# A change to a kernel

A Trainium2 kernel in raw Bass. Each change is traced through the code before it is run; then its result is given, and at the end why.

## The inputs

From the reference program:

~~~python
kernel_name = 'mk_recurrent_d2_jaxref_r8_782e93'
~~~

The reference program's inputs, by name, type and shape:

~~~text
L0_attn_x: float32 [8, 512, 128]
L0_attn_Wq: float32 [128, 128]
L0_attn_bq: float32 [128]
L0_attn_Wk: float32 [128, 128]
L0_attn_bk: float32 [128]
L0_attn_Wv: float32 [128, 128]
L0_attn_bv: float32 [128]
L0_attn_Wf: float32 [128, 128]
L0_attn_bf: float32 [128]
L0_ffn_centroids: float32 [64, 128]
L0_ffn_expert_biases: float32 [64]
L0_ffn_Ws_up: float32 [128, 64]
L0_ffn_Ws_down: float32 [64, 128]
L0_ffn_W_up: float32 [64, 128, 64]
L0_ffn_W_down: float32 [64, 64, 128]
L1_attn_W: float32 [512, 128]
L1_attn_b: float32 [512]
L1_attn_ln_w: float32 [128]
L1_attn_ln_b: float32 [128]
L1_ffn_router_w: float32 [8, 128]
L1_ffn_w1: float32 [8, 128, 512]
L1_ffn_w2: float32 [8, 512, 128]
~~~

## The kernel

This version passes the check below. Parts that the changes do not touch are left out, as marked.

~~~python
import numpy as np
import concourse.bass as bass
from concourse import mybir
from contextlib import ExitStack
ALU = mybir.AluOpType
ACT = mybir.ActivationFunctionType
AX = mybir.AxisListType
F32 = mybir.dt.float32
BF16 = mybir.dt.bfloat16
F16 = mybir.dt.float16
P = 128
D = 128
BATCH, SEQ = 8, 512
NTOK = BATCH * SEQ
TOK = 512
TILES = TOK // P
PASSES = BATCH // 2
CH, DH = 16, 8
GT = 32
NG = P // GT
KT = CH * GT // P
SCALE = 8.0
LN_EPS = 1e-5
E0, K0 = 64, 8
E1, K1 = 8, 2
CAPACITY = int(1.25 * NTOK * K1 / E1) + 1
UNITS = 32
WS = 64.0
QS = 16.0
MS = 1024.0
MS_TWICE = float(np.full(2, MS, np.float16).view(np.float32)[0])
ROWS = 4 * DH
ZROWS = ROWS + 1
KROWS = ZROWS + 2
BROWS = 2 * 32 + 1
class Stage:
    def __init__(self, i, p):
        self.i, self.p = i, p
    def at(self, per, k):
        return self.i * (2 * per) + (self.p * per + k)
    def own(self, per, k):
        return self.i * per + k
    def next(self):
        return Stage(self.i, 1) if self.p == 0 else Stage(self.i + 1, 0)
    def tokens(self):
        return bass.ds(self.i * (2 * TOK) + self.p * TOK, TOK)
    def first(self):
        return isinstance(self.i, int) and self.i == 0 and self.p == 0
    def last(self):
        return isinstance(self.i, int) and self.i == PASSES - 1 and self.p == 1
    def ending(self):
        return isinstance(self.i, int) and self.i == PASSES - 1
    def after_next(self):
        return Stage(self.i + 1, self.p)
def passes(eng, body):
    body(0)
    with eng.Fori(1, PASSES - 1) as i:
        body(i)
    body(PASSES - 1)
def apart(eng):
    eng.nop(nofuse=True)
def attention_phase(nc, io, scratch, ident, identh, consts_ready, sel, sel_built):
    with ExitStack() as ctx:
        def sb(name, shape, dt=F32):
            return ctx.enter_context(nc.sbuf_tensor(name, shape, dt))
        def sem(name):
            return ctx.enter_context(nc.semaphore(name))
# ... lines 68 to 72 left out
        onerows = sb("a_onerows", [BROWS, P], BF16)
        bv = sb("a_bv", [P, KT, DH])
        cent = sb("a_cent", [P, E0])
        ebias = sb("a_ebias", [P, E0])
        xin = [sb(f"a_xin{p}", [P, TILES, D]) for p in range(2)]
        xn = [sb(f"a_xn{p}", [P, TILES, D]) for p in range(2)]
        stats = sb("a_stats", [P, TILES, 6])
        meanvar = sb("a_meanvar", [P, TILES, 2])
        rstd = sb("a_rstd", [P, TILES, 1])
        vareps = sb("a_vareps", [P, TILES, 1])
        cvareps = sb("a_cvareps", [P, 1])
        neghalf = sb("a_neghalf", [P, TILES])
        xnT = sb("a_xnT", [P, TOK])
        xh = sb("a_xh", [P, TOK], F16)
        xl = sb("a_xl", [P, TOK], F16)
        full = [sb(f"a_{n}32", [P, TOK]) for n in "qk"]
        parts = [sb(f"a_{n}parts", [P, 2, TOK], F16) for n in "qk"]
        wscaled = [sb(f"a_ws{n}", [P, D]) for n in "qk"]
        stack = [[sb(f"a_{n}stack{p}", [KROWS, KT, NG, TILES, P], F16) for p in range(2)] for n in "qk"]
        vtmp = sb("a_vtmp", [P, TOK // GT, KT, DH])
        vst = [sb(f"a_vst{p}", [P, TOK // GT, KT, 32]) for p in range(2)]
        probs = sb("a_probs", [P, 2, NG, 512])
        mx = [sb(f"a_mx{p}", [P, KT, NG]) for p in range(2)]
        zeros = sb("a_zeros", [P, TOK])
        mneg = sb("a_mneg", [P, 2, KT, NG], F16)
        mT = sb("a_mT", [P, GT], F16)
        oT = sb("a_oT", [P, CH, 32])
        rden = sb("a_rden", [P, CH, 1])
        ctx_sb = sb("a_ctx", [P, D])
        res = sb("a_res", [P, D])
        xkeep = sb("a_xkeep", [P, TILES, D])
        cstats = sb("a_cstats", [P, 6])
        cmv = sb("a_cmv", [P, 2])
        crstd = sb("a_crstd", [P, 1])
# ... lines 107 to 119 left out
        cw = sb("a_cw", [P, TILES, E0])
        cwhl = sb("a_cwhl", [P, TILES, 2, E0], F16)
        cwT = sb("a_cwT", [P, TOK], F16)
        score = ctx.enter_context(nc.psum_tensor("a_score", [P, 2, 512], F32))
        mxps = ctx.enter_context(nc.psum_tensor("a_mxps", [P, 2, 2, 512], F32))
        ops = ctx.enter_context(nc.psum_tensor("a_ops", [P, 512], F32))
        misc = ctx.enter_context(nc.psum_tensor("a_misc", [P, 512], F32))
        misch = misc[:].bitcast(F16)
        w_in = sem("a_w_in")
        x_in = [sem(f"a_x_in{p}") for p in range(2)]
# ... lines 130 to 132 left out
        misc_full, misc_free = sem("a_misc_full"), sem("a_misc_free")
        first_part, split, xsplit = sem("a_first_part"), sem("a_split"), sem("a_xsplit")
        x_out = sem("a_x_out")
        qk_in = [sem(f"a_qk_in{p}") for p in range(2)]
        parts_out = [sem(f"a_{x}parts_out") for x in "qk"]
        small = sem("a_small")
        init = [sem(f"a_init{p}") for p in range(2)]
        b_in, b_parts, first_in = sem("a_b_in"), sem("a_b_parts"), sem("a_first_in")
        qk_w_in, w_scaled = sem("a_qk_w_in"), sem("a_w_scaled")
        vinit = [sem(f"a_vinit{p}") for p in range(2)]
        v_ready = sem("a_v_ready")
        score_full, exp_done = sem("a_score_full"), sem("a_exp_done")
        mx_full, mx_done = sem("a_mx_full"), sem("a_mx_done")
        mneg_done, mT_done = sem("a_mneg_done"), sem("a_mT_done")
# ... lines 147 to 156 left out
        W_LOADS = 2 + 1 + NG + 2
        STACK_LOADS = 2 * 2
        STORES = (4, 2)
        EARLY = ("xnT", "q", "k")
        MID = ["V", "logits", "cn3p", "sTp", "xnT", "cn0", "q", "k", "cn1", "cwT", "cn2"]
        FIRST = ["cwTp" if x == "cn3p" else x for x in MID if x != "sTp"]
        SIXTH = [x for x in MID if x not in EARLY]
        START = [("xnT", 0), ("q", 0), ("k", 0), ("V", 0), ("logits", 0), ("xnT", 1), ("q", 1), ("k", 1)]
        LAST = ["cn3p", "sTp", "cn0", "cn1", "cn2", "cn3", "sT"]
        OFFSET = len(START) + len(FIRST) - len(MID)
        def misc_use(s, name):
            if isinstance(s, str):
                return START.index((name, int(s[-1])))
            if s.first():
                return len(START) + FIRST.index(name)
            if s.last():
                return OFFSET + len(MID) * (BATCH - 2) + len(SIXTH) + LAST.index(name)
            return s.at(len(MID), OFFSET + (SIXTH if s.ending() else MID).index(name))
        SLOTS = {(0, 2): ["V"], (0, 3): ["logits"], (1, 0): ["cn3p"], (1, 1): ["sTp"], (1, 3): ["xnT"],
                 (2, 0): ["cn0"], (2, 1): ["q"], (2, 2): ["k"], (2, 3): ["cn1"], (3, 1): ["cwT"], (3, 3): ["cn2"]}
        def slot(s, tau, kt):
            names = SLOTS.get((tau, kt), [])
            if s.first() and (tau, kt) == (1, 0):
                return ["cwTp"]
            skip = ("sTp",) if s.first() else ()
            if s.ending():
                skip = EARLY + ("V", "logits", "cwT") if s.last() else EARLY
            return [x for x in names if x not in skip]
        def prepared(s, name):
            if name == "cwTp":
                return s
            return s.after_next() if name in EARLY else s.next()
        def mx_pairs(s, tau, kt):
            ahead = tau + 1 if kt == 0 else tau + 2
            js = ((6, 7), (0, 1), (2, 3), (4, 5))[kt]
            if s.last() and ahead > TILES - 1:
                return []
            return [(ahead, j) for j in js]
        def period(f):
            def body(i):
                for p in range(2):
                    for tau in range(TILES):
                        f(Stage(i, p), tau)
            return body
        NONE, SECOND = Stage(0, 0), Stage(0, 1)
        PRE, PRE2 = "pre0", "pre1"
        def stack_load(eng, n, side, a, tiles, done):
            r = 2 * DH * a
            into = stack[side][n.p][r:r + 2 * DH, :, :, tiles].rearrange("r k g n x -> r (k g) (n x)")
            there = scratch["kparts"][n.p] if side else scratch["qparts"][n.p, a]
            eng.dma_start(into, there.rearrange("u j k g x -> (u j) (k g) x")[
                :, :, tiles.start * P:tiles.stop * P]).then_inc(done, 16)
        def first_tile_in(eng, side):
            eng.wait_ge(parts_out[side], 16 * STORES[side])
            for a in range(2):
                stack_load(eng, NONE, side, a, slice(0, 1), first_in)
        def constant_rows(eng, p, side):
            row = stack[side][p][ROWS:KROWS].rearrange("r k g n x -> r (k g n x)").bitcast(F32)
            eng.memset(row, MS_TWICE if side else 0.0).then_inc(init[p], 1)
        def constant_values(eng, p):
            eng.memset(vst[p][:], 0.0).then_inc(vinit[p], 1)
            eng.wait_ge(vinit[p], 1)
            eng.memset(vst[p][:, :, :, DH:DH + 1], 1.0).then_inc(vinit[p], 1)
        block = ctx.enter_context(nc.Block())
        @block.sync
        def _(sp):
            x_t = io["x"].rearrange("(n p) d -> p n d", p=P)
            def load_x(s):
                apart(sp)
                sp.dma_start(xin[s.p][:], x_t[:, bass.ds(s.i * (2 * TILES) + s.p * TILES, TILES), :]
                             ).then_inc(x_in[s.p], 16)
            def parts_to_dram(n, side):
                if not (isinstance(n.i, int) and n.i == 0):
                    sp.wait_ge(qk_in[n.p], n.own(16 * STACK_LOADS, 0))
                    apart(sp)
                sp.wait_ge(split, n.at(2, side + 1))
                apart(sp)
                for a in range(2):
                    for u in range(1 if side else 2):
                        there = scratch["kparts"][n.p, a] if side else scratch["qparts"][n.p, a, u]
                        sp.dma_start(there.rearrange("j k g x -> g (j k) x"), parts[side][:, a, :]
                                     ).then_inc(parts_out[side], 16)
            def stack_in(n, side):
                sp.wait_ge(parts_out[side], n.at(16 * STORES[side], 16 * STORES[side]))
                apart(sp)
                for a in range(2):
                    stack_load(sp, n, side, a, slice(0, TILES), qk_in[n.p])
            def other_tiles_in(side):
                for a in range(2):
                    stack_load(sp, NONE, side, a, slice(1, TILES), qk_in[0])
            def x_parts_out(n):
                sp.wait_ge(xsplit, n.at(2, 2))
                apart(sp)
                sp.dma_start(scratch["xh0"][:, n.tokens()], xh[:]).then_inc(x_out, 16)
                sp.dma_start(scratch["xl0"][:, n.tokens()], xl[:]).then_inc(x_out, 16)
            def max_rows(s, tau):
                where, at = (s if tau < TILES else s.next()), tau % TILES
                sp.wait_ge(mT_done, s.at(TILES, tau + 1))
                apart(sp)
                for q in range(CH // KT):
                    sp.dma_start(stack[0][where.p][ZROWS:KROWS, :, :, at, GT * q:GT * q + GT].rearrange(
                        "a k g t -> a (k g) t"), mT[GT * q:GT * q + GT]).then_inc(m_in, 16)
            def cw_store(s, n, name="cwT"):
                sp.wait_ge(misc_free, misc_use(s, name) + 1)
                apart(sp)
                sp.dma_start(scratch["cw0"][:, n.tokens()], cwT[:]).then_inc(cw_out, 16)
            def s_store(s, name, prev):
                sp.wait_ge(misc_free, misc_use(s, name) + 1)
                apart(sp)
                sp.dma_start(scratch["s0"][:, prev], sT[:]).then_inc(s_out, 16)
# ... lines 267 to 274 left out
            sp.dma_start(ebias[:], io["ebias"].broadcast_to([P, E0])).then_inc(w_in, 16)
            for cq in range(NG):
                sp.dma_start(bv[GT * cq:GT * cq + GT, :, :],
                             io["bv"].rearrange("o (k c j) -> o k c j", c=4, j=DH)[:, :, cq, :]
                             .broadcast_to([GT, KT, DH])).then_inc(w_in, 16)
            parts_to_dram(NONE, 0)
            first_tile_in(sp, 0)
# ... lines 282 to 288 left out
            x_parts_out(SECOND)
            sp.wait_ge(init[0], 2)
            max_rows(NONE, 0)
            def step(s, tau):
# ... lines 293 to 297 left out
                if tau == 0 and more:
                    if not s.first():
                        sp.wait_ge(score_full, s.at(64, 0))
                        apart(sp)
                    else:
                        sp.wait_ge(init[1], 2)
                    stack_in(n, 0)
                if more or tau < TILES - 1:
# ... lines 306 to 325 left out
        def _(pool):
            def inverse_std(n):
                pool.wait_ge(ln_eps, n.at(1, 1))
                pool.tensor_tensor(rstd[:], vareps[:], neghalf[:, 0:TILES].unsqueeze(2), ALU.pow
                                   ).then_inc(ln_rstd, 1)
            def split_low(s, n, side):
                pool.wait_ge(first_part, n.at(2, side + 1))
                if not n.first():
                    pool.wait_ge(parts_out[side], n.at(16 * STORES[side], 0))
                pool.tensor_tensor(parts[side][:, 1, :], full[side][:], parts[side][:, 0, :], ALU.subtract
                                   ).then_inc(split, 1)
            def split_x(s, n):
                pool.wait_ge(misc_free, misc_use(s, "xnT") + 1)
                if not n.first():
                    pool.wait_ge(x_out, n.at(32, 0))
                pool.tensor_tensor(xh[:], xnT[:], zeros[:], ALU.add).then_inc(xsplit, 1)
                pool.wait_ge(xsplit, n.at(2, 1))
                pool.tensor_tensor(xl[:], xnT[:], xh[:], ALU.subtract).then_inc(xsplit, 1)
            def values(s, n):
                pool.wait_ge(misc_free, misc_use(s, "V") + 1)
                if isinstance(s, str):
                    pool.wait_ge(vinit[0], 2)
                elif not s.first():
                    pool.wait_ge(pv_done, s.at(16, 0))
                else:
                    pool.wait_ge(vinit[1], 2)
                pool.tensor_tensor(vst[n.p][:, :, :, 0:DH], vtmp[:],
                                   bv[:].unsqueeze(1).broadcast_to([P, TOK // GT, KT, DH]), ALU.add
                                   ).then_inc(v_ready, 1)
            def router_bias(s, n):
                pool.wait_ge(misc_free, misc_use(s, "logits") + 1)
                pool.tensor_tensor(biased[:], aff[:], ebias[:].unsqueeze(1).broadcast_to([P, TILES, E0]),
                                   ALU.add).then_inc(biased_done, 1)
            def router_weights(s, n):
                pool.wait_ge(dve_r, n.at(5, 5))
                pool.tensor_tensor(cw[:], wsel[:], wrec[:].broadcast_to([P, TILES, E0]), ALU.mult
                                   ).then_inc(pool_r, 1)
                pool.wait_ge(pool_r, n.at(3, 1))
                pool.tensor_tensor(cwhl[:, :, 0, :], cw[:], zeros[:, 0:TILES * E0].rearrange(
                    "p (t e) -> p t e", t=TILES), ALU.add).then_inc(pool_r, 1)
                pool.wait_ge(pool_r, n.at(3, 2))
                pool.tensor_tensor(cwhl[:, :, 1, :], cw[:], cwhl[:, :, 0, :], ALU.subtract).then_inc(pool_r, 1)
            def context(s, tau):
                pool.wait_ge(den_done, s.at(TILES, tau + 1))
                pool.tensor_tensor(ctx_sb[:].rearrange("p (c j) -> p c j", c=CH), oT[:, :, 0:DH],
                                   rden[:].broadcast_to([P, CH, DH]), ALU.mult).then_inc(ctx_done, 1)
                pool.wait_ge(ctx_done, s.at(TILES, tau + 1))
                pool.wait_ge(kept, s.at(1, 1))
                pool.tensor_tensor(res[:], ctx_sb[:], xkeep[:, tau, :], ALU.add).then_inc(res_done, 1)
            def context_norm(s, tau):
                pool.wait_ge(c_eps, s.at(TILES, tau + 1))
                pool.tensor_tensor(crstd[:], cvareps[:], neghalf[:, 0:1], ALU.pow).then_inc(c_rstd, 1)
                if not (s.first() and tau == 0):
                    pool.wait_ge(misc_full, misc_use(s, f"cn{tau - 1}" if tau else "cn3p") + 1)
                pool.wait_ge(c_rstd, s.at(TILES, tau + 1))
                apart(pool)
                pool.tensor_scalar(cn[:], res[:], cmv[:, 0:1], crstd[:], ALU.subtract, ALU.mult
                                   ).then_inc(cn_done, 1)
            pool.wait_ge(small, 2)
            inverse_std(NONE)
            split_low(PRE, NONE, 0)
            split_low(PRE, NONE, 1)
            inverse_std(SECOND)
            split_x(PRE, NONE)
            pool.wait_ge(w_in, 16 * W_LOADS)
            values(PRE, NONE)
            router_bias(PRE, NONE)
            split_low(PRE2, SECOND, 0)
            split_low(PRE2, SECOND, 1)
            split_x(PRE2, SECOND)
            pool.wait_ge(xsplit, 4)
            constant_rows(pool, 1, 0)
            pool.wait_ge(init[1], 1)
            constant_rows(pool, 1, 1)
            pool.wait_ge(init[1], 2)
            constant_values(pool, 1)
            def back(s):
                return Stage(s.i, 0) if s.p else Stage(s.i - 1, 1)
            def keep(s):
                pool.wait_ge(xn_ready, s.at(TILES, TILES))
                if not s.first():
                    pool.wait_ge(res_done, s.at(TILES, 0))
                pool.tensor_tensor(xkeep[:].rearrange("p n d -> p (n d)"), xn[s.p][:].rearrange("p n d -> p (n d)"),
                                   zeros[:], ALU.add).then_inc(kept, 1)
            def step(s, tau):
                n, m, more, further = s.next(), s.after_next(), not s.last(), not s.ending()
                before = (s, tau - 1) if tau else (back(s), TILES - 1)
                if tau == 2 and further:
                    split_x(s, m)
                if not (s.first() and tau == 0):
# ... lines 416 to 439 left out
        def _(act):
            def take(s, name, n):
                if name in ("q", "k"):
                    side = "qk".index(name)
                    act.wait_ge(misc_free, misc_use(s, name) + 1)
                    if not n.first():
# ... lines 446 to 449 left out
                if name == "xnT":
                    if not n.first():
                        act.wait_ge(xsplit, n.at(2, 0))
                    op = act.activation(xnT[:], misc[:], ACT.Copy)
                elif name == "logits":
# ... lines 455 to 483 left out
            def step(s, tau):
                for kt in range(KT):
                    for g in range(NG):
                        act.wait_ge(score_full, s.at(64, 16 * tau + 4 * kt + g + 1))
                        if g == 0 and not (s.first() and 4 * tau + kt < 2):
                            act.wait_ge(pv_done, s.at(16, 4 * tau + kt - 1))
                        act.activation(probs[:, kt % 2, g, :], score[:, g % 2, :], ACT.Exp,
                                       scale=SCALE / (QS * QS)
                                       ).then_inc(exp_done, 1)
                    for name in slot(s, tau, kt):
                        if name != "V":
                            take(s, name, prepared(s, name))
# ... lines 496 to 500 left out
        def _(pe):
            def use(s, name):
                v = misc_use(s, name)
                if not (isinstance(v, int) and v == 0):
                    pe.wait_ge(misc_free, v)
            def fill(s, name, n):
# ... lines 507 to 511 left out
                elif name in ("q", "k"):
                    if name == "q":
                        pe.wait_ge(misc_free, misc_use(s, "xnT") + 1)
                    if not n.first():
                        pe.wait_ge(split, n.at(2, 0))
                    pe.matmul(misc[:], onerows[:], brows[:, "qk".index(name)].rearrange("r n d -> r (n d)"),
                              start=True, stop=False)
                    for t in range(TILES):
                        op = pe.matmul(misc[:, t * P:t * P + P], xnT[:, t * P:t * P + P],
                                       wscaled["qk".index(name)][:], start=False, stop=(t == TILES - 1))
                elif name == "V":
                    op = pe.matmul(misc[:], wv[:], xnT[:], start=True, stop=True)
                elif name == "logits":
                    for t in range(TILES):
                        op = pe.matmul(misc[:, t * E0:t * E0 + E0], xnT[:, t * P:t * P + P], cent[:],
                                       start=True, stop=True)
                elif name in ("cwT", "cwTp"):
                    pe.wait_ge(pool_r, n.at(3, 3))
# ... lines 530 to 537 left out
                else:
                    pe.wait_ge(misc_free, misc_use(s, "cn3p" if name == "sTp" else "cn3") + 1)
                    op = pe.matmul(misc[:], wf[:], cT[:], start=True, stop=True)
                op.then_inc(misc_full, 1)
            def maxima(s, ahead, j):
                where = s if ahead < TILES else s.next()
                at = ahead % TILES
                if j == 0 and at == 0 and ahead:
                    if s.first() and where.p:
                        pe.wait_ge(init[1], 2)
                    pe.wait_ge(qk_in[where.p], where.own(16 * STACK_LOADS, 16 * STACK_LOADS))
                if not (s.first() and 8 * ahead + j < 2):
                    pe.wait_ge(mx_done, s.at(32, 8 * ahead + j - 1))
                qt = j // 2
                for k in range(2):
                    g = 2 * (j % 2) + k
                    op = pe.matmul(mxps[:, j % 2, k, :], stack[0][where.p][0:ZROWS, qt, g, at, :],
                                   stack[1][where.p][0:ZROWS, :, g, at, :], start=True, stop=True)
                op.then_inc(mx_full, 1)
            def scores(s, tau, kt, g):
                if kt == 0 and g == 0:
                    pe.wait_ge(m_in, s.at(64 * TILES, 64 * tau + 64))
                if not (s.first() and 16 * tau + 4 * kt + g < 2):
                    pe.wait_ge(exp_done, s.at(64, 16 * tau + 4 * kt + g - 1))
                pe.matmul(score[:, g % 2, :], stack[1][s.p][0:KROWS, kt, g, tau, :],
                          stack[0][s.p][0:KROWS, :, g, tau, :], start=True, stop=True).then_inc(score_full, 1)
            def weighted(s, tau, kt, half):
                pe.wait_ge(exp_done, s.at(64, 16 * tau + 4 * kt + 4))
                if kt == 0:
                    if tau == 0:
                        pe.wait_ge(v_ready, s.at(1, 1))
                    if not (s.first() and tau == 0):
                        pe.wait_ge(o_out, s.at(TILES, tau))
                for g in range(NG):
                    op = pe.matmul(ops[GT * g:GT * g + GT, :], vst[half][:, tau * NG + g, kt, :],
                                   probs[:, kt % 2, g, :], start=(kt == 0), stop=(kt == KT - 1),
                                   skip_group_check=True)
                op.then_inc(pv_done, 1)
            pe.wait_ge(consts_ready, 4)
            fill(PRE, "xnT", NONE)
            pe.wait_ge(b_parts, 13)
            pe.wait_ge(w_scaled, 2)
            pe.wait_ge(w_in, 16 * W_LOADS)
            for name, second in START[1:]:
                fill((PRE, PRE2)[second], name, (NONE, SECOND)[second])
            pe.wait_ge(init[0], 2)
            pe.wait_ge(first_in, 16 * STACK_LOADS)
            for j in range(8):
# ... lines 586 to 589 left out
            def step(s, tau):
                for kt in range(KT):
                    pairs = mx_pairs(s, tau, kt)
                    scores(s, tau, kt, 0)
# ... lines 594 to 598 left out
                    elif tau:
                        weighted(s, tau - 1, KT - 1, s.p)
                    elif not s.first():
                        weighted(Stage(s.i, 0) if s.p else Stage(s.i - 1, 1), TILES - 1, KT - 1, 1 - s.p)
                    scores(s, tau, kt, 2)
                    if pairs:
# ... lines 605 to 609 left out
            last = Stage(PASSES - 1, 1)
            weighted(last, TILES - 1, KT - 1, 1)
            fill(last, "cn3", last)
            fill(last, "sT", last)
        @block.vector
        def _(dve):
            def statistics(n):
                dve.wait_ge(x_in[n.p], n.own(16, 16))
                for t in range(TILES):
                    dve.bn_stats(stats[:, t, :], xin[n.p][:, t, :]).then_inc(ln_stats, 1)
                dve.wait_ge(ln_stats, n.at(TILES, TILES))
                if not (isinstance(n.i, int) and n.i == 0 and n.p == 0):
                    dve.wait_ge(xn_ready, n.at(TILES, 0))
                apart(dve)
                for t in range(TILES):
                    dve.bn_aggr(meanvar[:, t, :], stats[:, t, :]).then_inc(ln_aggr, 1)
                dve.wait_ge(ln_aggr, n.at(TILES, TILES))
                dve.tensor_scalar(vareps[:], meanvar[:, :, 1:2], LN_EPS, None, ALU.add).then_inc(ln_eps, 1)
            def normalise(n):
                dve.wait_ge(ln_rstd, n.at(1, 1))
                for t in range(TILES):
                    dve.tensor_scalar(xn[n.p][:, t, :], xin[n.p][:, t, :], meanvar[:, t, 0:1], rstd[:, t, :],
                                      ALU.subtract, ALU.mult).then_inc(xn_ready, 1)
            def transpose_values(s, n):
                dve.wait_ge(misc_full, misc_use(s, "V") + 1)
                if not n.first():
                    dve.wait_ge(v_ready, n.at(1, 0))
                dve.transpose(vtmp[:].rearrange("p g k j -> p (g k j)"), misc[:]).then_inc(misc_free, 1)
            def transpose_rows(s, n, side):
                dve.wait_ge(misc_full, misc_use(s, "qk"[side]) + 1)
                if not n.first():
                    dve.wait_ge(split, n.at(2, 0))
                dve.transpose(full[side][:], misc[:]).then_inc(misc_free, 1)
            def maximum(s, ahead, j):
                dve.wait_ge(mx_full, s.at(32, 8 * ahead + j + 1))
                g = 2 * (j % 2)
                dve.tensor_reduce(mx[ahead % 2][:, j // 2, g:g + 2], mxps[:, j % 2, :, :], AX.X, ALU.max
                                  ).then_inc(mx_done, 1)
            def minus_maximum(s, ahead):
                m = mx[ahead % 2][:]
                dve.wait_ge(mx_done, s.at(32, 8 * ahead + 8))
                dve.tensor_scalar(mneg[:, 0], m, -1.0 / MS, None, ALU.mult).then_inc(mneg_done, 1)
                dve.wait_ge(mneg_done, s.at(2 * TILES, 2 * ahead + 1))
                dve.scalar_tensor_tensor(mneg[:, 1], m, -1.0 / MS, mneg[:, 0], ALU.mult, ALU.subtract
                                         ).then_inc(mneg_done, 1)
                dve.wait_ge(mneg_done, s.at(2 * TILES, 2 * ahead + 2))
                if not (s.first() and ahead == 0):
                    dve.wait_ge(m_in, s.at(64 * TILES, 64 * ahead))
                dve.transpose(mT[:], mneg[:].rearrange("p a k g -> p (a k g)")).then_inc(mT_done, 1)
            def context(s, tau):
                dve.wait_ge(pv_done, s.at(16, 4 * tau + 4))
                if not (s.first() and tau == 0):
                    dve.wait_ge(ctx_done, s.at(TILES, tau))
                dve.transpose(oT[:].rearrange("p c j -> p (c j)"), ops[:]).then_inc(o_out, 1)
            def denominators(s, tau):
                dve.wait_ge(o_out, s.at(TILES, tau + 1))
                dve.reciprocal(rden[:], oT[:, :, DH:DH + 1]).then_inc(den_done, 1)
            def context_stats(s, tau):
                dve.wait_ge(res_done, s.at(TILES, tau + 1))
                dve.bn_stats(cstats[:], res[:]).then_inc(c_stats, 1)
            def context_meanvar(s, tau):
                dve.wait_ge(c_stats, s.at(TILES, tau + 1))
                if not (s.first() and tau == 0):
                    dve.wait_ge(cn_done, s.at(TILES, tau))
                apart(dve)
                dve.bn_aggr(cmv[:], cstats[:]).then_inc(c_aggr, 1)
            def context_vareps(s, tau):
                dve.wait_ge(c_aggr, s.at(TILES, tau + 1))
                dve.tensor_scalar(cvareps[:], cmv[:, 1:2], LN_EPS, None, ALU.add).then_inc(c_eps, 1)
            def largest(n):
                dve.wait_ge(biased_done, n.at(1, 1))
                apart(dve)
                for t in range(TILES):
                    dve.max(best[:, t, :], biased[:, t, :]).then_inc(best_done, 1)
            def choose(n):
                dve.wait_ge(best_done, n.at(TILES, TILES))
                apart(dve)
                for t in range(TILES):
                    dve.match_replace(dropped[:, t, :], best[:, t, :], biased[:, t, :], -3.0e38
                                      ).then_inc(drop_done, 1)
            def chosen_weights(n):
                dve.wait_ge(drop_done, n.at(TILES, TILES))
                dve.tensor_tensor(mask[:], dropped[:], biased[:], ALU.not_equal).then_inc(dve_r, 1)
                dve.wait_ge(dve_r, n.at(5, 1))
                dve.wait_ge(esig_done, n.at(1, 1))
                if not (isinstance(n.i, int) and n.i == 0 and n.p == 0):
                    dve.wait_ge(pool_r, n.at(3, 0))
                dve.scalar_tensor_tensor(wsel[:], esig[:], 1.0, mask[:], ALU.add, ALU.mult).then_inc(dve_r, 1)
            def weights(n):
                dve.wait_ge(dve_r, n.at(5, 2))
                dve.tensor_reduce(wsum[:], wsel[:], AX.X, ALU.add).then_inc(dve_r, 1)
                dve.wait_ge(dve_r, n.at(5, 3))
                dve.tensor_scalar(wsume[:], wsum[:], 2e-8, None, ALU.add).then_inc(dve_r, 1)
                dve.wait_ge(dve_r, n.at(5, 4))
                dve.reciprocal(wrec[:], wsume[:]).then_inc(dve_r, 1)
            def bias_rows():
                dve.wait_ge(b_in, 32)
                dve.tensor_scalar(bscaled[:], brow[:], QS, None, ALU.mult).then_inc(b_parts, 1)
                dve.wait_ge(b_parts, 3)
                dve.tensor_scalar(bpart[0][:], bscaled[:], 1.0, None, ALU.mult).then_inc(b_parts, 1)
                dve.wait_ge(b_parts, 4)
                dve.scalar_tensor_tensor(brest[:], bscaled[:], 1.0, bpart[0][:], ALU.mult, ALU.subtract
                                         ).then_inc(b_parts, 1)
                dve.wait_ge(b_parts, 5)
                dve.tensor_scalar(bpart[1][:], brest[:], 1.0, None, ALU.mult).then_inc(b_parts, 1)
                dve.wait_ge(b_parts, 6)
                dve.scalar_tensor_tensor(bpart[2][:], brest[:], 1.0, bpart[1][:], ALU.mult, ALU.subtract
                                         ).then_inc(b_parts, 1)
                dve.wait_ge(b_parts, 7)
                for a in range(3):
                    r = slice(32 * a, 32 * a + 1)
                    for side in range(2):
                        dve.tensor_scalar(brows[r, side], bpart[a][r, side].unsqueeze(1).broadcast_to([1, TILES, D]),
                                          1.0, None, ALU.mult).then_inc(b_parts, 1)
            def scaled_weights():
                dve.wait_ge(qk_w_in, 32)
                for side, w in enumerate((wq, wk)):
                    dve.tensor_scalar(wscaled[side][:], w[:], QS, None, ALU.mult).then_inc(w_scaled, 1)
            dve.memset(neghalf[:], -0.5).then_inc(small, 1)
            dve.memset(zeros[:], 0.0).then_inc(small, 1)
            dve.memset(brows[:], 0.0).then_inc(b_parts, 1)
            dve.memset(onerows[:], 1.0).then_inc(b_parts, 1)
            constant_values(dve, 0)
            statistics(NONE)
            normalise(NONE)
            scaled_weights()
            bias_rows()
            transpose_rows(PRE, NONE, 0)
            constant_rows(dve, 0, 0)
            transpose_rows(PRE, NONE, 1)
            transpose_values(PRE, NONE)
            statistics(SECOND)
            constant_rows(dve, 0, 1)
            normalise(SECOND)
            transpose_rows(PRE2, SECOND, 0)
            transpose_rows(PRE2, SECOND, 1)
            for j in range(8):
                maximum(NONE, 0, j)
            minus_maximum(NONE, 0)
            for j in range(6):
                maximum(NONE, 1, j)
            def step(s, tau):
                n, m, more, further = s.next(), s.after_next(), not s.last(), not s.ending()
                before = (s, tau - 1) if tau else (Stage(s.i, 0) if s.p else Stage(s.i - 1, 1), TILES - 1)
                later = not (s.first() and tau == 0)
                for kt in range(KT):
                    if tau == 0 and kt == 3 and further:
                        statistics(m)
# ... lines 758 to 776 left out
                    for name in slot(s, tau, kt):
                        if name in ("q", "k"):
                            transpose_rows(s, m, "qk".index(name))
                        if name == "V":
                            transpose_values(s, n)
# ... lines 782 to 791 left out
UPC = (1, 4)
NQ = (UNITS + 1, UNITS)
SHARED = D // 2
RING = (6, 8)
LAG = 4
CHUNK = 8
JOBS = 2 * UNITS // CHUNK
YS = WS * WS
USES = (["prodT", "xnT", "logits", "f", "i", "z", "o", "rank", "cT", "cwT", "nT"], ["prodT"])
DVE_USES = ["prodT", "rank", "cT"]
ACT_USES = [u for u in USES[0] if u not in DVE_USES]
NBANKS = 3
PE_AT = {"prodT": 6, "xnT": 13, "logits": 14, "f": 15, "i": 16, "z": 17, "o": 18, "cT": 23, "rank": 24,
         "nT": 30, "cwT": 31}
ACT_AT = {"g": 3, "xnT": 13, "logits": 14, "f": 15, "i": 16, "z": 17, "o": 18, "share": 19, "nT": 30,
          "cwT": 31}
DVE_AT = {"prod": 4, "xadd": 6, "stats": 7, "norm": 10, "top0": 15, "lin_f": 16, "lin_i": 17, "top1": 18,
          "lin_o": 19, "scan": 20, "share": 21, "count": 22, "cstats": 24, "caggr": 25, "cnorm": 27, "cut": 28}
USES = (sorted(USES[0], key=lambda u: (PE_AT[u], USES[0].index(u))), USES[1])
DVE_USES = [u for u in USES[0] if u in DVE_USES]
ACT_USES = [u for u in USES[0] if u in ACT_USES]
POOL_AT = {"rstd": 8, "split": 14, "iz": 18, "crstd": 25, "s1": 31}
PER = {"unit": NQ, "c": (UNITS // UPC[0], UNITS // UPC[1]), "once": (1, 1), "prep": (1, 0),
# ... lines 815 to 818 left out
    def __init__(self, layer, i, p):
        Stage.__init__(self, i, p)
        self.layer = layer
    def n(self, counter, k):
        return self.layer * BATCH * PER[counter][0] + self.at(PER[counter][self.layer], k)
    def half(self, counter, k):
        return self.layer * PASSES * PER[counter][0] + self.own(PER[counter][self.layer], k)
    def first(self):
        return self.layer == 0 and Stage.first(self)
    def back(self):
        if self.p:
            return Turn(self.layer, self.i, 0)
        if self.layer and isinstance(self.i, int) and self.i == 0:
            return Turn(0, PASSES - 1, 1)
        return Turn(self.layer, self.i - 1, 1)
    def after_next(self):
        if isinstance(self.i, int) and self.i == PASSES - 1:
            return Turn(1, 0, self.p) if self.layer == 0 else None
        return Turn(self.layer, self.i + 1, self.p)
    def place(self, q):
        return self.p * NQ[self.layer] + q
    def tiles(self):
        return bass.ds(self.i * (2 * TILES) + self.p * TILES, TILES)
def rows(q):
    return P if q < UNITS else SHARED
def steps_at(table, q):
    return [k for k, v in table.items() if v == q]
def run_stages(eng, unit, follow):
    for layer in range(2):
        def body(i):
            for p in range(2):
                s = Turn(layer, i, p)
                for q in range(NQ[layer]):
                    if unit:
                        unit(s, q)
                    if not s.first() and follow:
                        follow(s.back(), q)
        passes(eng, body)
def build_selectors(pool, sel, built, step):
    layer, k = divmod(step, 3)
    if k == 0:
        pool.memset(sel[layer][:], 0.0).then_inc(built, 1)
        return
    pool.wait_ge(built, step)
    pattern = [[-1, UNITS // UPC[1]], [0, P]] if layer else [[-2, UNITS], [-1, 2], [0, P // 2]]
    v = sel[layer][:] if layer else sel[layer][:].rearrange("r n (a m) -> r n a m", a=2)
    pool.affine_select(out=v, in_=v, compare_op=ALU.not_equal, fill=WS, base=(k - 1) * -(E0, E1)[layer],
                       pattern=pattern, channel_multiplier=1).then_inc(built, 1)
def mixture_phase(nc, io, scratch, ident, identh, sel):
    with ExitStack() as ctx:
        def sb(name, shape, dt=F32):
            return ctx.enter_context(nc.sbuf_tensor("m_" + name, shape, dt))
        def sem(name):
            return ctx.enter_context(nc.semaphore("m_" + name))
        wuh, wul, wdh, wdl = ([sb(f"{n}{k}", [P, NQ[k], P], F16) for k in range(2)]
                              for n in ("wuh", "wul", "wdh", "wdl"))
        raw = [sb(f"raw{k}", [P, CHUNK, P]) for k in range(2)]
        raw_up, raw_down = sb("raw_up", [P, SHARED]), sb("raw_down", [SHARED, P])
        liftid = sb("liftid", [P, P], F16)
        xh = [sb(f"xh{p}", [P, TOK], F16) for p in range(2)]
        xl = [sb(f"xl{p}", [P, TOK], F16) for p in range(2)]
        cw = [sb(f"cw{p}", [P, TOK], F16) for p in range(2)]
        sT = [sb(f"sT{p}", [P, TOK]) for p in range(2)]
        xres = [sb(f"xres{p}", [P, TILES, D]) for p in range(2)]
        silu = sb("silu", [P, max(RING), TOK])
        hid = sb("hid", [P, max(RING), TOK])
        hidh, hidl = sb("hidh", [P, max(RING), TOK], F16), sb("hidl", [P, max(RING), TOK], F16)
        gT, prod = sb("gT", [P, TOK]), sb("prod", [P, TOK])
        xnew = sb("xnew", [P, TILES, D])
# ... lines 888 to 893 left out
        xn, xnT = sb("xn", [P, TILES, D]), sb("xnT", [P, TOK])
        oh, ol = sb("oh", [P, TOK], F16), sb("ol", [P, TOK], F16)
        tg = {g: sb("tanh_" + g, [P, TOK]) for g in "fizo"}
        gl = {g: sb("gate_" + g, [P, TOK]) for g in "fio"}
# ... lines 898 to 910 left out
        ones, earlier = sb("ones", [P, P], BF16), sb("earlier", [P, P], BF16)
        cwhl = sb("cwhl", [P, TILES, 2, E1], F16)
        cwT = sb("cwT", [2 * E1, TOK], F16)
        hps = ctx.enter_context(nc.psum_tensor("m_h", [P, 2, 512], F32))
        cps = ctx.enter_context(nc.psum_tensor("m_c", [P, 2, 512], F32))
        yps = ctx.enter_context(nc.psum_tensor("m_y", [P, 512], F32))
        mps = ctx.enter_context(nc.psum_tensor("m_m", [P, NBANKS, 512], F32))
# ... lines 918 to 934 left out
        W_LOADS = 5
        TOPS = 6 + 5 + 1
        SHARES = 2 + 2 + 2
        COUNTS = 1 + TILES
        PER.update(top=(TOPS, 0), shares=(SHARES, 0), counting=(COUNTS, 0))
        def bank(b, name):
            return mps[:, USES[b.layer].index(name) % NBANKS, :]
        JOB_AT = {(0, 0, 0, 2): 2, (0, 0, 0, 5): 3, (0, 0, 0, 9): 4, (0, 0, 0, 13): 5, (0, 0, 0, 17): 6,
# ... lines 943 to 945 left out
        def job_at(s, q):
            return JOB_AT.get((s.layer, s.i, s.p, q)) if isinstance(s.i, int) else None
        def chunk(j):
            layer = int(j > JOBS)
            k = j - layer * (JOBS + 1)
            return layer, k % 2, slice(k // 2 * CHUNK, k // 2 * CHUNK + CHUNK), k % 2
# ... lines 952 to 954 left out
            def load(s):
                n = s.layer
                if n:
                    before = Turn(0, s.i, s.p)
                    sp.wait_ge(parts_out, before.n("parts", 32))
                    apart(sp)
                    sp.wait_ge(cw_out, before.n("dma", 16))
                    apart(sp)
                sp.dma_start(xh[s.p][:], scratch[f"xh{n}"][:, s.tokens()]).then_inc(st_in[s.p], 16)
                sp.dma_start(xl[s.p][:], scratch[f"xl{n}"][:, s.tokens()]).then_inc(st_in[s.p], 16)
                r = slice(0, 2 * (E0, E1)[n])
                sp.dma_start(cw[s.p][r], scratch[f"cw{n}"][:, s.tokens()]).then_inc(st_in[s.p], 16)
            def load_ep(s):
                n = s.layer
                if n:
                    before = Turn(0, s.i, s.p)
                    sp.wait_ge(s_out, before.n("dma", 16))
                    apart(sp)
                    sp.wait_ge(x_out, before.n("x_out", 16))
                    apart(sp)
                sp.dma_start(sT[s.p][:], scratch[f"s{n}"][:, s.tokens()]).then_inc(ep_in[s.p], 16)
                x_t = (scratch["x1"] if n else io["x"]).rearrange("(n p) d -> p n d", p=P)
                sp.dma_start(xres[s.p][:], x_t[:, s.tiles(), :]).then_inc(ep_in[s.p], 16)
            def load_chunk(j):
                layer, side, units, k = chunk(j)
                src = io[("up", "down")[side] + str(layer)]
                sp.dma_start(raw[k][:], src[:, units, :]).then_inc(raw_in[k], 16)
# ... lines 982 to 998 left out
            def unit(s, q):
                j = job_at(s, q)
                if j is not None and JOBS < j <= 2 * JOBS - 2:
                    sp.wait_ge(wsplit, 2 * j + 4)
                    load_chunk(j + 2)
# ... lines 1004 to 1050 left out
            def unit(s, q):
                k, r, r0 = s.place(q), RING[s.layer], rows(q)
                pool.wait_ge(hi_done, s.n("unit", q + 1))
                if not (s.first() and q < min(RING)):
                    pool.wait_ge(dn_done, s.n("unit", q - min(RING) + 1))
                pool.tensor_tensor(hidl[0:r0, k % r, :], hid[0:r0, k % r, :], hidh[0:r0, k % r, :],
                                   ALU.subtract).then_inc(lo_done, 1)
# ... lines 1058 to 1089 left out
        def _(act):
            def high_part(s, q):
                k, r, r0 = s.place(q), RING[s.layer], rows(q)
                act.wait_ge(mul_done, s.n("unit", q + 1))
                if not (s.first() and q < min(RING)):
                    act.wait_ge(dn_done, s.n("unit", q - min(RING) + 1))
                act.activation(hidh[0:r0, k % r, :], hid[0:r0, k % r, :], ACT.Copy).then_inc(hi_done, 1)
            def unit(s, q):
                k = s.place(q)
                act.wait_ge(up_done, s.n("unit", q + 1))
                if not (s.first() and q < min(RING)):
                    act.wait_ge(mul_done, s.n("unit", q - min(RING) + 1))
                act.activation(silu[0:rows(q), k % RING[s.layer], :], hps[0:rows(q), k % 2, :], ACT.Silu,
                               scale=1.0 / WS).then_inc(silu_done, 1)
                if q:
                    high_part(s, q - 1)
                elif not s.first():
                    b = s.back()
                    high_part(b, NQ[b.layer] - 1)
            def follow(b, q):
                for name in steps_at(ACT_AT, q):
# ... lines 1111 to 1144 left out
                    elif name == "cwT":
                        if not b.first():
                            act.wait_ge(cw_out, b.n("dma", 0))
                        act.activation(cwT[:], src.bitcast(F16)[0:2 * E1, 0:TOK], ACT.Copy).then_inc(act_rel, 1)
                    elif name == "nT":
                        if not b.first():
# ... lines 1151 to 1160 left out
        def _(pe):
            def down(s, q):
# ... lines 1163 to 1170 left out
                if q == 0 and n:
                    pe.matmul(yps[:], liftid[:], xh[s.p][:], start=True, stop=False)
                    pe.matmul(yps[:], liftid[:], xl[s.p][:], start=False, stop=False)
                pe.matmul(yps[:], wdh[n][0:r0, q, :], hidh[0:r0, r, :], start=(q == 0 and not n), stop=False)
# ... lines 1175 to 1177 left out
            def unit(s, q):
# ... lines 1179 to 1189 left out
                dst, high, low = hps[0:rows(q), k, :], wuh[n][:, q, 0:rows(q)], wul[n][:, q, 0:rows(q)]
                pe.matmul(dst, high, xh[s.p][:], start=True, stop=False)
                pe.matmul(dst, high, xl[s.p][:], start=False, stop=False)
                pe.matmul(dst, low, xh[s.p][:], start=False, stop=True).then_inc(up_done, 1)
                if q < UNITS and q % UPC[n] == 0:
                    c = q // UPC[n]
# ... lines 1196 to 1200 left out
                    r = slice(0, 2 * (E0, E1)[n])
                    pe.matmul(cps[:, c % 2, :], sel[n][:, c, :], cw[s.p][r], start=True, stop=True
                              ).then_inc(c_done, 1)
                if q >= LAG:
# ... lines 1205 to 1225 left out
            def follow(b, q):
                for name in [u for u in USES[b.layer] if PE_AT[u] == q]:
# ... lines 1228 to 1237 left out
                    elif name == "logits":
                        pe.wait_ge(act_rel, b.n("act_rel", ACT_USES.index("xnT") + 1))
                        for t in range(TILES):
                            op = pe.matmul(dst[:, t * E1:t * E1 + E1], xnT[:, t * P:t * P + P], rw[:],
                                           start=True, stop=True)
                    elif name in "fizo":
                        op = pe.matmul(dst, wg[:, "fioz".index(name), :], xnT[:], start=True, stop=True)
                    elif name == "rank":
                        pe.wait_ge(counting, b.n("counting", COUNTS))
                        pe.matmul(dst[:, 0:TILES * E1], earlier[:], selh[:].rearrange("p t e -> p (t e)"),
                                  start=True, stop=False)
                        op = pe.matmul(dst[:, 0:TILES * E1], ones[:],
                                       taken[:, 0:TILES, :].rearrange("p t e -> p (t e)"), start=False, stop=True)
# ... lines 1251 to 1274 left out
            def lift(j, side, layer, src, part):
                high, low = ((wuh, wul), (wdh, wdl))[side]
                dve.tensor_scalar(high[layer][part], src[:], WS, None, ALU.mult).then_inc(wsplit, 1)
                dve.wait_ge(wsplit, 2 * j + 1)
                dve.scalar_tensor_tensor(low[layer][part], src[:], WS, high[layer][part], ALU.mult, ALU.subtract
                                         ).then_inc(wsplit, 1)
            def do_job(j):
                if j == JOBS:
                    dve.wait_ge(shared_in, 32)
                    lift(j, 0, 0, raw_up, (slice(None), UNITS, slice(0, SHARED)))
                    lift(j + 1, 1, 0, raw_down, (slice(0, SHARED), UNITS, slice(None)))
                    return
                layer, side, units, k = chunk(j)
                order = (j - layer) // 2 + 1
                dve.wait_ge(raw_in[k], 16 * order)
                lift(j + layer, side, layer, raw[k], (slice(None), units, slice(None)))
# ... lines 1291 to 1306 left out
            def wide(t):
                return t[:].broadcast_to(grid)
# ... lines 1309 to 1454 left out
def build_program(nc, io):
    def dram(name, shape, dt=F32):
        return nc.dram_tensor("t_" + name, shape, dt, kind="Internal").ap()
# ... lines 1458 to 1466 left out
    with ExitStack() as ctx:
        ident = ctx.enter_context(nc.sbuf_tensor("ident", [P, P], F32))
        identh = ctx.enter_context(nc.sbuf_tensor("identh", [P, P], F16))
        sel = [ctx.enter_context(nc.sbuf_tensor(f"sel{k}", [2 * (E0, E1)[k], UNITS // UPC[k], P], F16))
               for k in range(2)]
        sel_built = ctx.enter_context(nc.semaphore("sel_built"))
        consts_ready = ctx.enter_context(nc.semaphore("consts_ready"))
        with nc.Block() as block:
            @block.gpsimd
            def _(pool):
                pool.memset(ident[:], 0.0).then_inc(consts_ready, 1)
                pool.memset(identh[:], 0.0).then_inc(consts_ready, 1)
                pool.wait_ge(consts_ready, 2)
                for m in (ident, identh):
                    pool.affine_select(out=m[:], in_=m[:], compare_op=ALU.not_equal, fill=1.0, base=0,
                                       pattern=[[-1, P]], channel_multiplier=1).then_inc(consts_ready, 1)
        attention_phase(nc, io, scratch, ident, identh, consts_ready, sel, sel_built)
        mixture_phase(nc, io, scratch, ident, identh, sel)
def kernel(**inputs):
    import concourse.bacc as bacc
    from concourse.bass_utils import run_bass_kernel_spmd
    def permuted(w):
        return w.reshape(-1, KT, CH // KT, DH).transpose(0, 2, 3, 1).reshape(-1, D)
# ... lines 1490 to 1508 left out
    io = {k: nc.dram_tensor(k, v.shape, mybir.dt.from_np(v.dtype), kind="ExternalInput").ap()
          for k, v in arrays.items()}
    io["out"] = nc.dram_tensor("out", [NTOK, D], F32, kind="ExternalOutput").ap()
# ... lines 1512 to 1515 left out
~~~

## The check

Each version is built for the chip and then run in the instruction-level simulator with its race detector on. The run must end, and the outputs must be finite and agree with the reference within bounds. A version can fail by a data race, a semaphore race, a deadlock, NaN or inf, wrong values, a read of memory that it has not written, or a refusal by the build. The simulator fills memory that was never written with NaN and refuses most reads of bytes that still belong to an earlier tile.

## Change 1, to the kernel above

~~~diff
--- before.py
+++ after.py
@@ -30,8 +30,8 @@
 MS = 1024.0
 MS_TWICE = float(np.full(2, MS, np.float16).view(np.float32)[0])
 ROWS = 4 * DH
-ZROWS = ROWS + 1
-KROWS = ZROWS + 2
+KROWS = 128
+ZROWS = KROWS - 2
 BROWS = 2 * 32 + 1
 class Stage:
     def __init__(self, i, p):
@@ -88,7 +88,7 @@
         full = [sb(f"a_{n}32", [P, TOK]) for n in "qk"]
         parts = [sb(f"a_{n}parts", [P, 2, TOK], F16) for n in "qk"]
         wscaled = [sb(f"a_ws{n}", [P, D]) for n in "qk"]
-        stack = [[sb(f"a_{n}stack{p}", [KROWS, KT, NG, TILES, P], F16) for p in range(2)] for n in "qk"]
+        stack = [[sb(f"a_{n}stack{p}", [P, KT, NG, TILES, P], F16) for p in range(2)] for n in "qk"]
         vtmp = sb("a_vtmp", [P, TOK // GT, KT, DH])
         vst = [sb(f"a_vst{p}", [P, TOK // GT, KT, 32]) for p in range(2)]
         probs = sb("a_probs", [P, 2, NG, 512])
@@ -207,11 +207,12 @@
             eng.dma_start(into, there.rearrange("u j k g x -> (u j) (k g) x")[
                 :, :, tiles.start * P:tiles.stop * P]).then_inc(done, 16)
         def first_tile_in(eng, side):
+            eng.wait_ge(init[0], 2)
             eng.wait_ge(parts_out[side], 16 * STORES[side])
             for a in range(2):
                 stack_load(eng, NONE, side, a, slice(0, 1), first_in)
         def constant_rows(eng, p, side):
-            row = stack[side][p][ROWS:KROWS].rearrange("r k g n x -> r (k g n x)").bitcast(F32)
+            row = stack[side][p][:].rearrange("r k g n x -> r (k g n x)").bitcast(F32)
             eng.memset(row, MS_TWICE if side else 0.0).then_inc(init[p], 1)
         def constant_values(eng, p):
             eng.memset(vst[p][:], 0.0).then_inc(vinit[p], 1)
@@ -381,8 +382,11 @@
                 apart(pool)
                 pool.tensor_scalar(cn[:], res[:], cmv[:, 0:1], crstd[:], ALU.subtract, ALU.mult
                                    ).then_inc(cn_done, 1)
+            constant_rows(pool, 0, 0)
             pool.wait_ge(small, 2)
             inverse_std(NONE)
+            constant_rows(pool, 0, 1)
+            constant_rows(pool, 1, 0)
             split_low(PRE, NONE, 0)
             split_low(PRE, NONE, 1)
             inverse_std(SECOND)
@@ -393,11 +397,7 @@
             split_low(PRE2, SECOND, 0)
             split_low(PRE2, SECOND, 1)
             split_x(PRE2, SECOND)
-            pool.wait_ge(xsplit, 4)
-            constant_rows(pool, 1, 0)
-            pool.wait_ge(init[1], 1)
             constant_rows(pool, 1, 1)
-            pool.wait_ge(init[1], 2)
             constant_values(pool, 1)
             def back(s):
                 return Stage(s.i, 0) if s.p else Stage(s.i - 1, 1)
@@ -559,8 +559,8 @@
                     pe.wait_ge(m_in, s.at(64 * TILES, 64 * tau + 64))
                 if not (s.first() and 16 * tau + 4 * kt + g < 2):
                     pe.wait_ge(exp_done, s.at(64, 16 * tau + 4 * kt + g - 1))
-                pe.matmul(score[:, g % 2, :], stack[1][s.p][0:KROWS, kt, g, tau, :],
-                          stack[0][s.p][0:KROWS, :, g, tau, :], start=True, stop=True).then_inc(score_full, 1)
+                pe.matmul(score[:, g % 2, :], stack[1][s.p][:, kt, g, tau, :],
+                          stack[0][s.p][:, :, g, tau, :], start=True, stop=True).then_inc(score_full, 1)
             def weighted(s, tau, kt, half):
                 pe.wait_ge(exp_done, s.at(64, 16 * tau + 4 * kt + 4))
                 if kt == 0:
@@ -735,11 +735,9 @@
             scaled_weights()
             bias_rows()
             transpose_rows(PRE, NONE, 0)
-            constant_rows(dve, 0, 0)
             transpose_rows(PRE, NONE, 1)
             transpose_values(PRE, NONE)
             statistics(SECOND)
-            constant_rows(dve, 0, 1)
             normalise(SECOND)
             transpose_rows(PRE2, SECOND, 0)
             transpose_rows(PRE2, SECOND, 1)
~~~

### Trace

1. The diff in order.
- Constants: KROWS 35 to 128, ZROWS 33 to 126; ROWS stays 32.
- `stack` tiles: partition dim 35 to 128, free dims unchanged.
- `first_tile_in`: added wait `init[0]` >= 2.
- `constant_rows`: memset of the whole stack tile instead of rows 32:35.
- Pool prologue: `constant_rows` for (0,0), (0,1) and (1,0) placed early, (1,1) left after `split_x(PRE2, SECOND)`; the waits on `xsplit` 4, `init[1]` 1 and `init[1]` 2 removed.
- PE `scores`: rows 0:KROWS become `[:]`.
- DVE prologue: its two `constant_rows` calls removed.

2. Space and shape. KT = 16*32/128 = 4, NG = 4, TILES = 4, so a stack holds 4*4*4*128 = 8192 fp16, or 16 KiB per partition, for each of four stacks. That number depends on the free dims alone; allocation already reserved those bytes on every partition for a 35-row tile. Growth is zero. The bitcast to F32 gives 4096 words on 128 partitions, a plain SBUF memset on Pool, and Pool already issued that kind of memset for p = 1.

3. Row layout. `stack_load` uses r = 2*8*a: a = 0 gives rows 0:16 and a = 1 gives 16:32, so data fills 0:32. `max_rows` writes `stack[0][where.p][ZROWS:KROWS, ...]`, now 126:128, still two rows. Its destination is 2 by 16 by 32 = 1024 elements against `mT[GT * q:GT * q + GT]` of 32 by 32 = 1024, for q = 0..3, each incrementing `m_in` by 16, so 64 per tile as before. A DMA may start at partition 126; it is no engine operand.

4. Values: do the 93 extra rows change a product? In `maxima` the contraction covers 0:126. Rows 32:126 hold 0.0 on the q side and 1024 on the k side: finite, product 0. In `scores` rows 126 and 127 contribute 1024 times the two parts of -max/1024, as rows 33 and 34 did. MS_TWICE packs two fp16 1024 values in one fp32 word, so each fp16 column is 1024. `maxima` stops at 126, so it never includes the maximum rows. Both operands of each matmul start at partition 0 with equal row counts, 126 or 128. The arithmetic is unchanged.

5. New overlap: the memset now covers rows 0:32, which the stack loads write. Can a load land before the memset? For p = 0, the first tile goes through `first_tile_in`, which now does `eng.wait_ge(init[0], 2)`. Its increments are the two Pool memsets for p = 0, each +1, so 2 means both stacks of that half are complete. The wait is inside the helper, so whichever queue calls it for side 1 (that call is in a left-out line) carries it too. `other_tiles_in` is a closure over `sp`; lines 282-288 are left out, but whatever follows the printed `first_tile_in(sp, 0)` on SP is issued after that wait.

6. The p = 1 half. `init[1]` receives +1 from the early (1,0) and +1 from the late (1,1). In SP `step`, at s = (0,0), tau = 0, the branch `else: sp.wait_ge(init[1], 2)` stands directly before `stack_in(n, 0)` with n = (0,1). That load is ordered behind both memsets. `stack_in(n, 1)` is not printed (`step` is partly left out), though it can only be issued on SP, since `stack_in` uses `sp`. Whether it sits below that branch cannot be read; no printed line puts it earlier. The next load into p = 0, for stage (1,0), comes long after `init[0]` was waited on.

7. Other users of the stacks. `max_rows(NONE, 0)` comes after the kept `sp.wait_ge(init[0], 2)`. Max rows for p = 1 arise when tau reaches TILES, after SP's tau = 0 wait on `init[1]`. PE waits `init[0]` 2 and `first_in` 64 before its first maxima (64 = four loads of 16). For p = 1, `maxima` at ahead = 4, j = 0 waits `init[1]` 2 and then `qk_in[1]` for 64. `scores` runs after that on PE, with its `m_in` wait of 64*tau + 64. Every one of its 128 rows has been written: 0:32 by loads, 32:126 by memset, 126:128 by memset and then, on the q side, by `max_rows`. No unwritten read results.

8. Deadlock by the earlier waits? Pool's order is: memset (0,0), wait `small` 2, `inverse_std(NONE)`, memsets (0,1) and (1,0), then `split_low`. `small` comes from the first two DVE memsets. `inverse_std(NONE)` waits `ln_eps` 1, from `statistics(NONE)`, which needs `x_in[0]` 16 and DVE's own `constant_values`. None of these needs a stack load. So `init[0]` reaches 2 before Pool waits on `first_part`. SP's first stack load also waits `parts_out[0]` 64, which needs `split` 1, a later Pool step; the new wait is therefore normally met already. The x load is in left-out SP lines, and the added wait can only block if that load lies behind it. It does not: `parts_to_dram(NONE, 0)`, printed before `first_tile_in`, already needs data derived from x.

9. Late memset (1,1): Pool reaches it after `split_x(PRE2, SECOND)`, which depends on `misc_free` for the second xnT. The START fills need `misc`, weights and DVE transposes; SP has not begun `step` and PE has not begun its p = 1 maxima, so no cycle is printed. This memset already sat there.

10. Removed Pool waits. The Trainium skill's GPSIMD page warns that consecutive Pool instructions do not synchronise the cores with each other, so here the addresses of the neighbours are compared. Memset (0,0) touches `stack[0][0]`; `inverse_std` touches `rstd`; (0,1) and (1,0) touch `stack[1][0]` and `stack[0][1]`; `split_low` touches `parts`. Memset (1,1) touches `stack[1][1]` while its predecessor writes `xl`; `constant_values(pool, 1)` touches `vst[1]`, with its own `vinit[1]` wait inside. All are disjoint tensors. The xsplit 4 condition is still imposed for SP by `x_parts_out(SECOND)`, n.at(2,2) = 4, and for ACT's next xnT by n.at(2,0) = 4.

11. Semaphore ambiguity. Both increments of `init[0]` come from Pool, none from DVE any more, and every printed wait asks for 2, the total. The same holds for `init[1]`; the old wait at value 1 is gone. The partial value cannot satisfy anything printed. Removed DVE calls had no waits of their own, and the neighbouring transposes never touched the stacks.

12. Weighing. The riskiest new access is the whole-tile memset over data rows; for p = 0 `eng.wait_ge(init[0], 2)` closes it, and for p = 1 `sp.wait_ge(init[1], 2)` before `stack_in(n, 0)` closes it. What remains is the unprinted position of the side-1 load in SP `step`. The forecast is a pass, with a data race there as the leading alternative.

Verdict before the run: it passes the check (chance of passing: 88 in 100).

### Result

The version passed the check. It also gave the right result on a Trainium2 chip.

## Why change 1 passed

A near version produced NaN or inf:

~~~text
NonfiniteError: dt.float32@a_score_set:[[1024, 128], [1, 512]]_acted has 501 nonfinite elements, 0.76446533203125%
~~~

From that version to this one:

~~~diff
--- before.py
+++ after.py
@@ -31,6 +31,6 @@
 MS_TWICE = float(np.full(2, MS, np.float16).view(np.float32)[0])
 ROWS = 4 * DH
-ZROWS = ROWS + 1
-KROWS = ZROWS + 2
+KROWS = 128
+ZROWS = KROWS - 2
 BROWS = 2 * 32 + 1
 class Stage:
@@ -552,6 +552,6 @@
                 for k in range(2):
                     g = 2 * (j % 2) + k
-                    op = pe.matmul(mxps[:, j % 2, k, :], stack[0][where.p][:, qt, g, at, :],
-                                   stack[1][where.p][:, :, g, at, :], start=True, stop=True)
+                    op = pe.matmul(mxps[:, j % 2, k, :], stack[0][where.p][0:ZROWS, qt, g, at, :],
+                                   stack[1][where.p][0:ZROWS, :, g, at, :], start=True, stop=True)
                 op.then_inc(mx_full, 1)
             def scores(s, tau, kt, g):
~~~

The easiest place to break was the maximum pass. `max_rows` writes the two parts of -max/1024 into q-stack rows `ZROWS:KROWS`, and the k side holds 1024 there. `stack_load` rewrites only rows 0:32 for a new stage, so those two rows keep the maxima of the half's previous use, two stages back, when a half is reused. `maxima` must leave them out. The slices `stack[0][where.p][0:ZROWS, qt, g, at, :]` and `stack[1][where.p][0:ZROWS, :, g, at, :]` do so: they stop at 126, and the rows are 126 and 127. Rows 32:126 give 0 times 1024.

In the near version `maxima` contracted all rows, `[:]`, while ZROWS came from `ROWS + 1`, 33, so rows 33 and 34 were inside. On reuse, likely first in stage (1,0), each maximum came out as the new one less the old one. The score then kept about the old maximum, and `ACT.Exp` could overflow. The message fits: it names the activated `a_score` region, and 501 nonfinite elements at 0.76446533203125% is 501 of 65536, one [128, 512] tile. The stage is not named. The rule comes from the code. Moving ZROWS while keeping `[:]` would still have included the rows; not run.

The widened memset is ordered by the waits on `init[0]` and `init[1]`.

The trace in hindsight. The forecast was right. Step 4 decided the values: "`maxima` stops at 126, so it never includes the maximum rows" is the very line the near version lacked. It did not say that stale maxima survive into the half's next use, and step 12 ranked the memset as riskier. Steps 5 to 7 closed the memset against the loads with the `init` waits. The counts hold: 16 KiB per stack, 64 for `m_in` and `first_in`, 4 for `xsplit`. Step 6 rested partly on the unprinted `stack_in(n, 1)`, and step 5 on the left-out call for side 1; the pass, with the race detector on, settles both for the simulated run.

To carry over. When a matmul's contraction is widened to a whole tile, list what every row holds on the second use of that buffer, and keep out rows that still hold an earlier stage's values when the matmul reads them.
